# A change to a kernel

A Trainium2 kernel in Tile. Each change is traced through the code before it is run; then its result is given, and at the end why.

## The inputs

From the reference program:

~~~python
kernel_name = 'mk_hybrid_d2_jaxref_r8_54c0f6'
~~~

The reference program's inputs, by name, type and shape:

~~~text
L0_attn_a_x: float32 [4, 1024, 128]
L0_attn_a_Wqkv: float32 [128, 384]
L0_attn_a_bqkv: float32 [384]
L0_attn_a_Wo: float32 [128, 128]
L0_attn_a_bo: float32 [128]
L0_attn_b_Wqkv: float32 [128, 384]
L0_attn_b_bqkv: float32 [384]
L0_attn_b_r_sigma: float32 []
L0_attn_b_Wproj: float32 [128, 128]
L0_attn_b_bproj: float32 [128]
L0_ffn_W: float32 [8, 128, 128]
L0_ffn_b: float32 [8, 128]
L0_ffn_logits: float32 [8]
L0_ffn_u: float32 [8]
L1_attn_a_Wq: float32 [128, 128]
L1_attn_a_Wk: float32 [128, 128]
L1_attn_a_Wv: float32 [128, 128]
L1_attn_a_u: float32 [16, 8]
L1_attn_a_v: float32 [16, 8]
L1_attn_a_Wo: float32 [128, 128]
L1_attn_a_bo: float32 [128]
L1_attn_b_Wq: float32 [128, 128]
L1_attn_b_bq: float32 [128]
L1_attn_b_Wk: float32 [128, 128]
L1_attn_b_bk: float32 [128]
L1_attn_b_Wv: float32 [128, 128]
L1_attn_b_bv: float32 [128]
L1_attn_b_Wo: float32 [128, 128]
L1_attn_b_bo: float32 [128]
L1_ffn_weight: float32 [128, 128]
L1_ffn_disha: float32 [64, 128]
~~~

## The kernel

This version passes the check below. Parts that the changes do not touch are left out, as marked.

~~~python
import math
from contextlib import ExitStack
import numpy as np
import concourse.bass as bass
import concourse.tile as tile
from concourse import mybir
from concourse._compat import with_exitstack
F32 = mybir.dt.float32
F32R = mybir.dt.float32r
BF16 = mybir.dt.bfloat16
I32 = mybir.dt.int32
U32 = mybir.dt.uint32
AF = mybir.ActivationFunctionType
ALU = mybir.AluOpType
AX = mybir.AxisListType
PSUM = bass.MemoryType.PSUM
B, T, C, H, D = 4, 1024, 128, 16, 8
NT = T // 128
SCALE = 1.0 / math.sqrt(D)
NEG = -1.0e30
EPS = 1e-5
L0A, L0B, L1A, L1B = range(4)
UNITS = [(0, 0), (0, 1), (1, 0), (0, 2), (1, 1), (2, 0), (0, 3), (1, 2),
         (2, 1), (3, 0), (1, 3), (2, 2), (3, 1), (2, 3), (3, 2), (3, 3)]
NE = 6
# ... lines 26 to 34 stand in the diff
    ctx.enter_context(tc.manual_schedule())
    cp = ctx.enter_context(tc.tile_pool(name="cp", bufs=1))
    sp = ctx.enter_context(tc.tile_pool(name="sp", bufs=1))
    dp = ctx.enter_context(tc.tile_pool(name="dp", bufs=2, space=bass.MemoryType.DRAM))
    pS = ctx.enter_context(tc.tile_pool(name="pS", bufs=NS, space=PSUM))
    pM = ctx.enter_context(tc.tile_pool(name="pM", bufs=NM, space=PSUM))
    pX = ctx.enter_context(tc.tile_pool(name="pX", bufs=1, space=PSUM))
    ev = ["act"]
    def load(name, shape, src=None, dt=F32):
        t = cp.tile(shape, dt, tag=name, name=name)
        nc.sync.dma_start(t, io[name] if src is None else src)
        return t
    def bc(name, cols):
        t = cp.tile([128, cols], F32, tag=name + "_bc", name=name + "_bc")
        nc.sync.dma_start(t, io[name].partition_broadcast(128) if len(io[name].shape) == 1
                          else io[name].to_broadcast([128, cols]))
        return t
    X = [cp.tile([128, NT, C], F32, tag=f"x{b}", name=f"x{b}") for b in range(B)]
    nc.sync.dma_start(X[0], io["x"][0].rearrange("(t p) c -> p t c", p=128))
    ident = load("ident", [128, 128])
    w0a = load("w0a", [128, 384])
    b0a = load("b0a", [128, 2])
    b0av = bc("b0av", 128)
    for b in range(1, B):
# ... lines 59 to 96 stand in the diff
    w0b = load("w0b", [128, 384])
    b0b = load("b0b", [128, 2])
# ... lines 99 to 108 stand in the diff
    b1b = load("b1b", [128, 4])
    b1bv = bc("b1bv", 128)
    wo1b = load("wo1b", [128, 128])
    bo1b = bc("bo1b", 128)
    def misc():
        return pM.tile([128, 512], F32, tag="mx", name="misc")
    def evac(dst, src, bias=None):
        if ev[0] == "act":
            nc.scalar.activation(dst, src, AF.Identity, bias=0.0 if bias is None else bias, scale=1.0)
        elif bias is None:
            nc.vector.tensor_copy(dst, src)
        else:
            nc.vector.tensor_scalar(dst, src, bias, None, op0=ALU.add)
# ... lines 122 to 138 left out
    def setup_ffn():
        nc.scalar.activation(g1, lu[:, 8:16], AF.Ln)
        nc.scalar.activation(g2, g1, AF.Ln, scale=-1.0)
# ... lines 142 to 151 left out
        nc.vector.tensor_copy(gm[:, 2:3], gi[:, 0:1])
        nc.vector.tensor_copy(gm[:, 3:4], io_p)
        nc.vector.tensor_scalar(gm[:, 1:2], gm[:, 2:3], 128.0, gm[:, 3:4], op0=ALU.mult, op1=ALU.add)
# ... lines 155 to 162 stand in the diff
        m = misc()
        nc.tensor.transpose(m[:, 0:128], ww, ident)
        nc.vector.tensor_tensor(wf1, m[:, 0:128], dd, ALU.add)
    PJ = 880
    SIMPLE = [("ev", 1150), ("pool", 1250)]
    def I(fn, pe=0, post=(), dep=False):
        return fn, pe, list(post), dep
    def ln_items(x, dst):
        st = [None]
        def stats(lo):
            if lo == 0:
                st[0] = (sp.tile([128, NT, 6], F32, tag="st", bufs=2, name="st"),
                         sp.tile([128, NT, 2], F32, tag="mv", bufs=2, name="mv"))
# ... lines 176 to 187 left out
        def norm(lo):
            r = st[1]
            for t in range(lo, lo + 2):
                if ev[0] == "act":
                    nc.scalar.activation(dst[0][:, t, :], x[:, t, :], AF.Identity, bias=r[:, 1, t:t + 1],
                                         scale=r[:, 0, t:t + 1])
                else:
                    nc.vector.tensor_scalar(dst[0][:, t, :], x[:, t, :], r[:, 0, t:t + 1], r[:, 1, t:t + 1],
                                            op0=ALU.mult, op1=ALU.add)
# ... lines 197 to 208 stand in the diff
            evac(dst[0][:, 512 * c:512 * c + 512], m)
        return [I(lambda c=c: go(c), pe=460, post=[("ev", 560)], dep=c == 0) for c in (0, 1)]
    def s512(tag, dt=F32):
        return sp.tile([128, 512], dt, tag=tag, bufs=2 if tag in ("f0", "hi", "lo") else 1, name=tag)
    def split(xf, hi, scr, pat, c, rows=128):
        lo = s512("lo", F32R)
        nc.gpsimd.tensor_tensor(lo[:rows], xf, hi[:rows].bitcast(F32), ALU.subtract)
        for s, part in enumerate(pat):
            nc.sync.dma_start(scr[s][:, 512 * c:512 * c + 512],
                              (hi if part == "h" else lo)[:rows].bitcast(F32))
    def mm(dst, w, rhs):
        nc.tensor.matmul(dst, w, rhs, start=True, stop=True)
# ... lines 221 to 223 left out
        u = U()
        u.l, u.b = l, b
        return u
# ... lines 227 to 238 stand in the diff
                u.A = dp.tile([3, 128, T], F32, tag="as", bufs=2, name="as_")
                u.B = dp.tile([3, 128, T], F32, tag="bs", bufs=2, name="bs_")
                u.sd = sp.tile([128, NT, H], F32, tag="sd", bufs=1, name="sd")
                u.vs = sp.tile([128, NT, C], F32, tag="vs", bufs=1, name="vs")
        items.insert(0, I(alloc))
        def proj(w, c):
            m = misc()
            mm(m, w, xt[0][:, 512 * c:512 * c + 512])
            return m
        def simple(w, bias, scr, pat, c):
            m = proj(w, c)
            f, hi = s512("f0"), s512("hi", F32R)
            evac(f, m, bias)
            evac(hi, m, bias)
            split(f, hi, scr, pat, c)
        def vproj(w, bias, c):
            m = misc()
            for t in range(4):
                mm(m[:, 128 * t:128 * t + 128], xt[0][:, 512 * c + 128 * t:512 * c + 128 * t + 128], w)
            dst = u.V[:, 4 * c:4 * c + 4, :, 0:8]
            src = m.rearrange("p (t h d) -> p t h d", t=4, h=H)
            if bias is None:
                evac(dst, src)
            else:
                nc.vector.tensor_tensor(dst, src, bias.rearrange("p (h d) -> p h d", h=H).unsqueeze(1)
                                        .to_broadcast([128, 4, H, D]), ALU.add)
# ... lines 265 to 303 left out
        else:
# ... lines 305 to 320 left out
            if l == L1A:
                def qa(c):
                    m = proj(w1a[:, 0:128], c)
# ... lines 324 to 329 stand in the diff
                    hold["tab"] = tab(512 * c)
                def qb(c):
                    m = proj(w1a[:, 128:256], c)
                    hold["s"] = s512("f2")
                    evac(hold["s"], m, uv1a[:, 2:3])
                    rot(hold["a"], hold["s"], hold["tab"], u.A, "hlh", c, True)
# ... lines 336 to 363 stand in the diff
                    m = proj(w1b[:, 256 * k:256 * k + 128], c)
                    hold["x"] = s512("f%d" % k)
                    evac(hold["x"], m, b1b[:, 2 * k:2 * k + 1])
# ... lines 367 to 381 left out
        fq, fk, fu = FQ[ring], FK[ring], FU[ring]
# ... lines 383 to 428 left out
    NCH = {L0A: 2, L1A: 3, L1B: 2}
    def b_items(u, g, ring):
        l = u.l
# ... lines 432 to 477 stand in the diff
            m = misc()
            nc.tensor.transpose(m[0:32, 0:128], mq.rearrange("p j h t -> p (j h t)"), ident)
            hi = sp.tile([32, 128], F32R, tag="mhi", bufs=2, name="mhi")
            lo = sp.tile([32, 128], F32R, tag="mlo", bufs=2, name="mlo")
            nc.vector.tensor_scalar(hi, m[0:32, 0:128], -1.0, None, op0=ALU.mult)
            nc.vector.scalar_tensor_tensor(lo, m[0:32, 0:128], -1.0, hi.bitcast(F32), op0=ALU.mult, op1=ALU.subtract)
            ms = dp.tile([2, 32, 128], F32, tag="ms", bufs=4, name="ms")
            nc.sync.dma_start(ms[0], hi.bitcast(F32))
            nc.sync.dma_start(ms[1], lo.bitcast(F32))
            for j in range(2):
                src = ms.rearrange("s (j r) p -> s j (r p)", j=2)[:, j, :]
                nc.sync.dma_start(FQ[ring][64 * j + 32:64 * j + 34].bitcast(F32), src)
# ... lines 490 to 502 stand in the diff
        for qc in range(2):
            kts = list(range(NT))
# ... lines 505 to 513 stand in the diff
        kd = slice(128 * kt, 128 * kt + 128)
        dg = kt - 4 * qc
# ... lines 516 to 540 stand in the diff
        elif l == L1A and dg == 0:
# ... lines 542 to 562 stand in the diff
            for c in range(4):
# ... lines 564 to 584 stand in the diff
                return
            ri = sp.tile([128, 4, 4], F32, tag="ri", bufs=2, name="ri")
            if l == L1A:
# ... lines 588 to 591 left out
                ev = sp.tile([128, 4, 4, 8], F32, tag="ev", bufs=2, name="ev")
# ... lines 593 to 603 left out
    def chain_D(u):
# ... lines 605 to 610 left out
        items = []
# ... lines 612 to 619 left out
        items.append(I(lambda: badd(bo), 0, [("pool", 2400)]))
        ot_l = []
        items.append(I(lambda: ot_l.append(u.O)))
        items += tr_items(ot_l, ott)
        items += [I(lambda c=c: outp(ott, wo, c), PJ, [("dve", 640)], not c) for c in range(2)]
        xn, xt = [], []
        items += ln_items(x, xn) + tr_items(xn, xt)
        if l in (L0A, L0B):
            items.append(I(lambda: badd(bf0), 0, [("pool", 2400)]))
        items += [I(lambda c=c: outp(xt, wf, c), PJ, [("dve", 640)], not c) for c in range(2)]
        if l == L1B:
            items.append(I(lambda: nc.sync.dma_start(io["out"][b].rearrange("(t p) c -> p t c", p=128), x), 0, (),
                           True))
        return items
    us = [unit_new(l, b) for l, b in units]
    for u in us:
# ... lines 636 to 641 stand in the diff
        return "act" if free["act"] <= free["dve"] + evbias[0] else "dve"
    evbias = [0.0]
    def go(fn, pe, post, ready, m):
        ev[0] = pick_ev()
        t = max(free["pe"], ready) if pe else max(ready, free["pe"] if m != "x" else ready)
        if pe:
# ... lines 648 to 654 stand in the diff
            t = max(free[eng], t + HOP) + d
            free[eng] = t
        fn()
        return t
    def alone(v):
        return v + 1 == NQ or us[quarters[v + 1][0]].l == L0B
    csteps = []
    bsteps = []
    qinfo = {}
    cpos = 0.0
# ... lines 665 to 690 stand in the diff
    e_out = 0
    ci, chp = 0, 0
    bi_ = 0
    pend = []
    m_ready = {}
    f_ready = {}
    f_next = 0
# ... lines 698 to 703 stand in the diff
    bg_end = 0.0
    bg_last = -1e9
    chain_done = {}
    unit_avdone = {}
# ... lines 708 to 737 stand in the diff
            cand.append((r, 0, "hot"))
        cprog = csteps[ci][3] if ci < len(csteps) else cpos
        if ci < len(csteps):
# ... lines 741 to 766 stand in the diff
            fn, pe, post, dep = it
            r = start
            if dep:
                r = max(r, bg_end + HOP)
            if pe:
                r = max(r, xfree[0])
# ... lines 773 to 779 stand in the diff
        now = [c for c in cand if c[0] <= t]
        if now:
            c = min(now, key=lambda c: c[1])
# ... lines 783 to 788 stand in the diff
            if pe:
                xfree.append(e)
                xfree.pop(0)
# ... lines 792 to 813 stand in the diff
                pend.append((v, i, x, e + HOP))
                chp = 0
                ci += 1
        elif kind == "AV":
            v, i, x, r = pend.pop(0)
# ... lines 819 to 824 stand in the diff
                ev[0] = pick_ev()
                rest = norm_item(us[n], g, last)
                t2 = max(free[ev[0]], e + HOP) + 520
                free[ev[0]] = t2
                av_free = t2 + HOP
# ... lines 830 to 843 stand in the diff
                def after2(e, v=v):
                    m_ready[v] = e + 6000.0
                def after1(e, f2=f2, after2=after2):
                    hot.insert(0, (e + HOP, f2, 60, [("dve", 300)], after2))
                hot.append((e, f1, 0, [("dve", 250)], after1))
        else:
            it, start, tag = bgq.pop(0)
            fn, pe, post, dep = it
            e = go(fn, pe, post, c[0], "full" if pe else "x")
            if pe:
                free_at = free["pe"] + HOP + sum(d for eng, d in post if eng in ("ev", "dve"))
                xfree.append(free_at)
                xfree.pop(0)
            bg_end = max(bg_end, e)
            bg_last = free["pe"]
            if tag is not None:
                chain_done[tag] = bg_end
    assert ci == len(csteps) and not pend and bi_ == len(bsteps) and not hot
def _layout(i):
    def P(a, flip=False):
        a = np.asarray(a)
        lead = a.shape[:-1]
        a = a.reshape(*lead, 4, 2, 2, 8)
        if flip:
            a = a.reshape(*lead, 4, 2, 2, 2, 4)[..., ::-1, :].reshape(*lead, 4, 2, 2, 8)
        n = len(lead)
        return a.transpose(*range(n), n + 3, n, n + 2, n + 1).reshape(*lead, 128)
    cat = lambda *a: np.ascontiguousarray(np.concatenate(a, axis=-1))
    col = lambda *a: np.ascontiguousarray(np.stack(a, axis=-1))
# ... lines 873 to 877 left out
    d |= {"w0b": cat(P(W[:, :128]), P(W[:, 128:256]), W[:, 256:]),
          "b0b": col(P(bb[:128]), P(bb[128:256])), "b0bv": bb[None, 256:],
          "wo0b": i["L0_attn_b_Wproj"], "bo0b": i["L0_attn_b_bproj"][None],
          "rs": np.asarray(i["L0_attn_b_r_sigma"]).reshape(1, 1),
          "ffw": i["L0_ffn_W"].reshape(1024, 128), "ffb": i["L0_ffn_b"],
# ... lines 883 to 890 stand in the diff
    d |= {"w1b": cat(P(wq), P(wq, True), P(wk), P(wk, True), wv),
          "b1b": col(P(bq), P(bq, True), P(bk), P(bk, True)), "b1bv": i["L1_attn_b_bv"][None],
# ... lines 893 to 901 left out
    bits = (cc.view(np.uint32).astype(np.uint64) + 0x800) & 0xFFFFF000
    hi = bits.astype(np.uint32).view(f32)
# ... lines 904 to 914 stand in the diff
    import concourse.bacc as _bacc
    from concourse.bass_utils import run_bass_kernel_spmd as _run
# ... lines 917 to 927 left out
~~~

## The check

Each version is built for the chip and then run in the instruction-level simulator with its race detector on. The run must end, and the outputs must be finite and agree with the reference within bounds. A version can fail by a data race, a semaphore race, a deadlock, NaN or inf, wrong values, a read of memory that it has not written, or a refusal by the build. The simulator fills memory that was never written with NaN and refuses most reads of bytes that still belong to an earlier tile. Tile gives a tile its slot at its first write; tiles of one tag take their slots in the order in which the code first writes them, while other ready work may be reordered; a deadlock over slots is found when the kernel is built. The race detector takes semaphore waits and drains, with what follows from them, as order. Queue order serves between TensorE's matmuls and transposes, except in the row-tile case below; on another engine it does not order a compute instruction's write after an earlier compute instruction's read, whatever the distance. It also counts as data races, when nothing orders them, two engines on one PSUM bank and 32-partition quadrant, reads included; two matmuls from different row tiles of one tiling mode into one bank and quadrant; and two Pool instructions in which different Q7 cores both read or both write the same 16 partitions, the cores being counted from each operand's start partition. A wait on an engine's compute instruction covers its earlier compute instructions. Most reads of SBUF or PSUM bytes last written under another tensor's name are refused, padding included.

## Change 1, to the kernel above

~~~diff
--- before.py
+++ after.py
@@ -26,9 +26,42 @@
 NS = 3
 NM = 4
 GRP = 1
+PRJ = 0.3
+FILL = True
+FT = 0.6
+MAXF = 8
+BR = 8.0
+LEADC = 5
+KICK = True
 BGAP = 800.0
 LEAD = 9000.0
 HOP = 120.0
+class Gate:
+    P = 4096 / 1.2
+    def __init__(self):
+        self.tick, self.act, self.last, self.warm = 0, 0.0, 0.0, False
+    def at(self, t):
+        while t >= (self.tick + 1) * self.P:
+            self.warm = self.act >= (0.385 if self.warm else 0.765) * self.P
+            self.tick += 1
+            self.last, self.act = self.act, 0.0
+    def load(self, t):
+        self.at(t)
+        return (self.last + self.act) / (self.P + t - self.tick * self.P)
+    def run(self, t, ns, rows):
+        while ns > 0:
+            self.at(t)
+            d = min(ns, 214.0)
+            ns -= d
+            d *= 1.0 if self.warm else 2.0
+            end = (self.tick + 1) * self.P
+            a = min(d, end - t)
+            self.act += a * rows
+            t += d
+            if d > a:
+                self.at(t)
+                self.act += (d - a) * rows
+        return t
 @with_exitstack
 def tile_hybrid(ctx: ExitStack, tc: tile.TileContext, io: dict, units=UNITS):
     nc = tc.nc
@@ -59,38 +92,46 @@
         nc.sync.dma_start(X[b], io["x"][b].rearrange("(t p) c -> p t c", p=128))
     idb = cp.tile([128, 128], BF16, tag="idb", name="idb")
     nc.vector.tensor_copy(idb, ident)
-    sel = load("sel", [128, 36])
+    zb = cp.tile([128, 9], BF16, tag="zb", name="zb")
+    nc.vector.memset(zb, 0.0)
     ones16 = load("ones16", [128, 16])
+    k512 = cp.tile([128, 1], F32, tag="k512", name="k512")
+    npow = cp.tile([128, NT], F32, tag="npow", name="npow")
+    nc.gpsimd.memset(npow, -0.5)
     mb_a = cp.tile([128, 512], BF16, tag="mb_a", name="mb_a")
     mb_l1 = cp.tile([128, 512], BF16, tag="mb_l1", name="mb_l1")
-    nc.gpsimd.memset(mb_a, 0.0)
-    nc.gpsimd.memset(mb_l1, 0.0)
     mc_a = cp.tile([128, 128], BF16, tag="mc_a", name="mc_a")
     mc_l1 = cp.tile([128, 129], BF16, tag="mc_l1", name="mc_l1")
     mc_u = cp.tile([128, 2, 128], BF16, tag="mc_u", name="mc_u")
-    for m in (mc_a, mc_l1, mc_u):
-        nc.gpsimd.memset(m, 0.0)
-    for m, pattern, base, mult in ((mb_a[:, 0:128], [[1, 128]], 0, -1), (mb_l1[:, 128:256], [[-1, 128]], 0, 1),
-                                   (mb_l1[:, 256:384], [[1, 128]], -2, -1), (mb_l1[:, 384:385], [[0, 1]], 126, -1),
-                                   (mc_a, [[-1, 128]], 0, 1),
-                                   (mc_l1[:, 0:1], [[0, 1]], -1, 1), (mc_l1[:, 1:129], [[1, 128]], 0, -1),
-                                   (mc_u, [[0, 2], [-1, 128]], -2, 1)):
-        nc.gpsimd.affine_select(m, m, pattern=pattern, compare_op=ALU.is_ge, fill=NEG, base=base,
-                                channel_multiplier=mult)
-    npow = cp.tile([128, NT], F32, tag="npow", name="npow")
-    nc.gpsimd.memset(npow, -0.5)
+    def masks(*parts):
+        for m, pattern, base, mult in parts:
+            nc.gpsimd.affine_select(m, m, pattern=pattern, compare_op=ALU.is_ge, fill=NEG, base=base,
+                                    channel_multiplier=mult)
+    def setup_masks(l1):
+        for m in (mb_l1, mc_l1, mc_u) if l1 else (mb_a, mc_a):
+            nc.gpsimd.memset(m, 0.0)
+        if l1:
+            masks((mb_l1[:, 128:256], [[-1, 128]], 0, 1), (mb_l1[:, 256:384], [[1, 128]], -2, -1),
+                  (mb_l1[:, 384:385], [[0, 1]], 126, -1), (mc_l1[:, 0:1], [[0, 1]], -1, 1),
+                  (mc_l1[:, 1:129], [[1, 128]], 0, -1), (mc_u, [[0, 2], [-1, 128]], -2, 1))
+        else:
+            masks((mb_a[:, 0:128], [[1, 128]], 0, -1), (mc_a, [[-1, 128]], 0, 1))
     FQ = [cp.tile([128, 2, T], F32R, tag=f"fq{i}", name=f"fq{i}") for i in range(3)]
     FK = [cp.tile([128, 2, T], F32R, tag=f"fk{i}", name=f"fk{i}") for i in range(3)]
     FU = [cp.tile([128, 2, T], F32R, tag=f"fu{i}", name=f"fu{i}") for i in range(3)]
-    for t in FQ + FU:
-        nc.gpsimd.memset(t.bitcast(F32), 0.0)
-    fki = sp.tile([128, 1024], F32, tag="e", bufs=6, name="fki")
+    nc.vector.memset(FQ[0].bitcast(F32), 0.0)
+    fki = sp.tile([128, 1024], F32, tag="e", bufs=NE, name="fki")
     for j in range(2):
         nc.sync.dma_start(fki[64 * j + 32:64 * j + 64, :], io["fki"])
-    for i in range(3):
+    fk_set = set()
+    def setup_fk(i):
+        fk_set.add(i)
+        if i:
+            nc.gpsimd.memset(FQ[i].bitcast(F32), 0.0)
         for j in range(2):
+            r = slice(64 * j + 32, 64 * j + 64)
             for hp in range(2):
-                nc.vector.tensor_copy(FK[i][64 * j + 32:64 * j + 64, hp, :], fki[64 * j + 32:64 * j + 64, :])
+                nc.vector.tensor_copy(FK[i][r, hp, :], fki[r, :])
     av = cp_av = pX.tile([128, 512], F32, tag="av", name="av")
     nc.vector.memset(av, 0.0)
     wo0a = load("wo0a", [128, 128])
@@ -99,10 +140,8 @@
     wo0b = load("wo0b", [128, 128])
     b0bv, bo0a, bo0b = bc("b0bv", 128), bc("bo0a", 128), bc("bo0b", 128)
     rs = bc("rs", 1)
-    w1a = load("w1a", [128, 384])
-    w1at = load("w1at", [128, 384])
+    w1a = load("w1a", [128, 512])
     uv1a = load("uv1a", [128, 3])
-    u1a = bc("u1a", 128)
     wo1a = load("wo1a", [128, 128])
     bo1a = bc("bo1a", 128)
     w1b = load("w1b", [128, 640])
@@ -155,8 +194,8 @@
         nc.vector.tensor_copy(off, gm[:, 1:3])
         nc.gpsimd.indirect_dma_start(wf0, None, io["ffw"], bass.IndirectOffsetOnAxis(off[:, 0:1], 0))
         nc.gpsimd.indirect_dma_start(bf0, None, io["ffb"], bass.IndirectOffsetOnAxis(off[:, 1:2], 0))
-        ww = sp.tile([128, 128], F32, tag="e", bufs=6, name="ww")
-        dd = sp.tile([128, 128], F32, tag="e", bufs=6, name="dd")
+        ww = sp.tile([128, 128], F32, tag="e", bufs=NE, name="ww")
+        dd = sp.tile([128, 128], F32, tag="e", bufs=NE, name="dd")
         nc.sync.dma_start(ww, io["f1w"])
         nc.sync.dma_start(dd[0:64, :], io["f1d"])
         nc.sync.dma_start(dd[64:128, :], io["f1d"])
@@ -197,12 +236,10 @@
         return ([I(lambda t=t: stats(t), post=[("dve", 560)], dep=t == 0) for t in (0, 2, 4, 6)]
                 + [I(rstd, post=[("pool", 500), ("dve", 100)], dep=True)]
                 + [I(lambda t=t: norm(t), post=[("ev", 800)], dep=t == 0) for t in (0, 2, 4, 6)])
-    def tr_items(src, dst, pad=False):
+    def tr_items(src, dst):
         def go(c):
             if c == 0:
-                dst.append(sp.tile([128, T + 2], F32, tag="xt", bufs=2, name="xt"))
-                if pad:
-                    nc.gpsimd.memset(dst[0][:, T:T + 2], 0.0)
+                dst.append(sp.tile([128, T], F32, tag="xt", bufs=2, name="xt"))
             m = misc()
             for t in range(4):
                 nc.tensor.transpose(m[:, 128 * t:128 * t + 128], src[0][:, 4 * c + t, :], ident)
@@ -227,12 +264,12 @@
     def chain_A(u):
         l, b = u.l, u.b
         xn, xt = [], []
-        items = ln_items(X[b], xn) + tr_items(xn, xt, pad=(l == L1A))
+        items = ln_items(X[b], xn) + tr_items(xn, xt)
         def alloc():
-            u.V = sp.tile([128, NT, H, 9], F32, tag="v", bufs=2, name="v")
+            u.V = sp.tile([128, NT, H, 9], F32, tag="v", bufs=3, name="v")
             nc.gpsimd.memset(u.V[:, :, :, 8:9], 1.0)
-            u.qs = dp.tile([4, 128, T], F32, tag="qs", bufs=3, name="qs")
-            u.ks = dp.tile([4, 128, T], F32, tag="ks", bufs=3, name="ks")
+            u.qs = dp.tile([4, 128, T], F32, tag="qs", bufs=4, name="qs")
+            u.ks = dp.tile([4, 128, T], F32, tag="ks", bufs=4, name="ks")
             if l == L0B:
                 u.kn = dp.tile([2, 2, 16, T], F32, tag="kn", bufs=3, name="kn")
             if l == L1A:
@@ -324,6 +361,7 @@
                     hold["a"] = s512("f1")
                     evac(hold["a"], m, uv1a[:, 1:2])
                     f, hi = s512("f0"), s512("hi", F32R)
+                    hold["q"] = f
                     evac(f, m, uv1a[:, 0:1])
                     evac(hi, m, uv1a[:, 0:1])
                     split(f, hi, u.qs, "hlhl", c)
@@ -336,28 +374,50 @@
                     hold["tab"] = tab(T + 512 * c)
                 def qc(c):
                     rot(hold["a"], hold["s"], hold["tab"], u.B, "hlh", c, True)
-                def token(t):
+                def ka(c):
+                    m = proj(w1a[:, 256:384], c)
+                    f, hi = s512("f0"), s512("hi", F32R)
+                    evac(f, m)
+                    evac(hi, m)
+                    split(f, hi, u.ks, "hhll", c)
+                    pr = hold["pr"] = s512("f3")
+                    nc.gpsimd.tensor_tensor(pr[:, 0:511], hold["q"][:, 0:511], f[:, 1:512], ALU.mult)
+                    if c:
+                        nc.gpsimd.memset(pr[:, 511:512], 0.0)
+                        nc.gpsimd.tensor_copy(k512, f[:, 0:1])
+                    else:
+                        nc.gpsimd.tensor_tensor(pr[:, 511:512], hold["q"][:, 511:512], k512, ALU.mult)
+                def dots(c):
                     m = misc()
-                    s0 = 128 * t
-                    mm(m[:, 0:128], xt[0][:, s0:s0 + 128], w1at[:, 0:128])
-                    mm(m[:, 128:384], xt[0][:, s0 + 1:s0 + 129], w1at[:, 128:384])
-                    q = sp.tile([128, 128], F32, tag="qt", bufs=2, name="qt")
-                    nc.vector.tensor_tensor(q, m[:, 0:128], u1a, ALU.add)
-                    nc.vector.tensor_tensor(q, m[:, 128:256], q, ALU.mult)
-                    nc.vector.tensor_reduce(u.sd[:, t, :], q.rearrange("p (h d) -> p h d", h=H), AX.X, ALU.add)
-                    evac(u.vs[:, t, :], m[:, 256:384])
+                    for t in range(4):
+                        mm(m[:, 16 * t:16 * t + 16], hold["pr"][:, 128 * t:128 * t + 128], ones16)
+                    evac(u.sd[:, 4 * c:4 * c + 4, :], m[:, 0:64].rearrange("p (t h) -> p t h", t=4))
+                def values(c):
+                    m = misc()
+                    for t in range(4):
+                        mm(m[:, 128 * t:128 * t + 128], xt[0][:, 512 * c + 128 * t:512 * c + 128 * t + 128],
+                           w1a[:, 384:512])
+                    evac(u.V[:, 4 * c:4 * c + 4, :, 0:8], m.rearrange("p (t h d) -> p t h d", t=4, h=H))
+                    f = s512("f%d" % (1 + c)).rearrange("p (t c) -> p t c", t=4)
+                    evac(f, m.rearrange("p (t c) -> p t c", t=4))
+                    nc.sync.dma_start(u.vs[0:127, 4 * c:4 * c + 4, :], f[1:128])
+                    if c:
+                        nc.sync.dma_start(u.vs[127:128, 3:7, :], f[0:1])
+                        nc.sync.dma_start(u.vs[127:128, 7, :], u.A[0, 127:128, 0:128])
+                    else:
+                        nc.sync.dma_start(u.vs[127:128, 0:3, :], f[0:1, 1:4, :])
                 def last():
                     sdl = u.sd[:, NT - 1, :]
                     nc.gpsimd.affine_select(sdl, sdl, pattern=[[0, H]], compare_op=ALU.is_ge, fill=NEG,
                                             base=126, channel_multiplier=-1)
-                for c in range(2):
+                for c in (1, 0):
                     items += [I(lambda c=c: qa(c), PJ, [("ev", 1650), ("pool", 1250)], True),
-                              I(lambda c=c: simple(w1a[:, 256:384], None, u.ks, "hhll", c), PJ, SIMPLE),
+                              I(lambda c=c: ka(c), PJ, [("ev", 1100), ("pool", 2500)]),
+                              I(lambda c=c: dots(c), 380, [("ev", 110)], True),
                               I(lambda c=c: qb(c), PJ, [("ev", 600), ROT]),
                               I(lambda c=c: qc(c), 0, [ROT])]
                 for c in range(2):
-                    items.append(I(lambda c=c: vproj(w1at[:, 256:384], None, c), PJ, [("ev", 560)]))
-                items += [I(lambda t=t: token(t), 650, [("dve", 600), ("ev", 300)]) for t in range(NT)]
+                    items.append(I(lambda c=c: values(c), PJ, [("ev", 1120)]))
                 items.append(I(last, 0, [("pool", 150)], True))
             else:
                 def ra(k, c):
@@ -432,46 +492,42 @@
         F = (FQ[ring], FU[ring])
         fk = FK[ring]
         raw = [None]
-        def one(hp, qt, ci, chunk):
+        def one(hp, qt, ci, chunk, j):
             if raw[0] is None:
                 raw[0] = sp.tile([128, 2, 2, NT, NCH[l]], F32, tag="raw", bufs=2, name="raw")
                 if l == L0A:
                     nc.gpsimd.memset(raw[0], -3.0e38)
-            ps = []
             runs = []
             for i, (f, k) in enumerate(chunk):
                 if runs and runs[-1][0] == f and runs[-1][1] + runs[-1][2] == k:
                     runs[-1][2] += 1
                 else:
                     runs.append([f, k, 1, i])
-            for j in range(2):
-                ps.append(pM.tile([128, 512], F32, tag="mx", name="mx"))
+            ps = pM.tile([128, 512], F32, tag="mx", name="mx")
+            acc, w = raw[0][:, j, hp, qt, ci:ci + 1], 128 * len(chunk)
+            r = slice(64 * j, 64 * j + 64)
             for f, k, n, at in runs:
-                for j in range(2):
-                    r = slice(64 * j, 64 * j + 64)
-                    nc.tensor.matmul(ps[j][:, 128 * at:128 * (at + n)], F[f][r, hp, 128 * qt:128 * qt + 128],
-                                     fk[r, hp, 128 * k:128 * (k + n)], start=at == 0, stop=True,
-                                     skip_group_check=True)
-            for j in range(2):
-                acc, w = raw[0][:, j, hp, qt, ci:ci + 1], 128 * len(chunk)
-                if ci == 0 and l != L1B:
-                    lo = 128 if l == L1A and qt < NT - 1 else 0
-                    mk = (mb_a if l == L0A else mb_l1)[:, lo:lo + w]
-                    mx = sp.tile([128, 512], BF16, tag="scr", bufs=1, name="scr")
-                    nc.vector.tensor_tensor_reduce(mx[:, 0:w], ps[j][:, 0:w], mk, 1.0, -3.0e38, ALU.add, ALU.max, acc)
-                else:
-                    nc.vector.tensor_reduce(acc, ps[j][:, 0:w], AX.X, ALU.max)
+                nc.tensor.matmul(ps[:, 128 * at:128 * (at + n)], F[f][r, hp, 128 * qt:128 * qt + 128],
+                                 fk[r, hp, 128 * k:128 * (k + n)], start=at == 0, stop=True, skip_group_check=True)
+            if ci == 0 and l != L1B:
+                lo = 128 if l == L1A and qt < NT - 1 else 0
+                mk = (mb_a if l == L0A else mb_l1)[:, lo:lo + w]
+                mx = sp.tile([128, 512], BF16, tag="scr", bufs=1, name="scr")
+                nc.vector.tensor_tensor_reduce(mx[:, 0:w], ps[:, 0:w], mk, 1.0, -3.0e38, ALU.add, ALU.max, acc)
+            else:
+                nc.vector.tensor_reduce(acc, ps[:, 0:w], AX.X, ALU.max)
         items = []
         for hp in range(2):
             for qt in range(NT):
                 for ci, ch in enumerate(chunks_b(l, qt)):
-                    items.append((len(ch), lambda hp=hp, qt=qt, ci=ci, ch=ch: one(hp, qt, ci, ch)))
+                    for j in range(2):
+                        items.append((len(ch), lambda hp=hp, qt=qt, ci=ci, ch=ch, j=j: one(hp, qt, ci, ch, j)))
         def fin1():
             mq = sp.tile([128, 2, 2, NT], F32, tag="mq", bufs=3, name="mq")
             raw.append(mq)
             nc.vector.tensor_reduce(mq, raw[0], AX.X, ALU.max)
             if l == L1A:
-                sdq = u.sd[:, :, 4 * g:4 * g + 4].rearrange("p t (h j) -> p j h t", h=2)
+                sdq = u.sd[:, :, 4 * g:4 * g + 4].rearrange("p t (j h) -> p j h t", h=2)
                 nc.vector.tensor_tensor(mq, mq, sdq, ALU.max)
         def fin2():
             mq = raw[1]
@@ -490,13 +546,13 @@
                 if l == L1A:
                     nc.sync.dma_start(FU[ring][64 * j + 32:64 * j + 34].bitcast(F32), src)
             if l == L1A:
-                sdq = u.sd[:, :, 4 * g:4 * g + 4].rearrange("p t (h j) -> p j h t", h=2)
+                sdq = u.sd[:, :, 4 * g:4 * g + 4].rearrange("p t (j h) -> p j h t", h=2)
                 ed = sp.tile([128, 2, 2, NT], F32, tag="ed", bufs=3, name="ed")
                 nc.gpsimd.tensor_tensor(ed, sdq, mq, ALU.subtract)
                 nc.scalar.activation(ed, ed, AF.Exp, scale=SCALE)
                 u.ed[g] = ed
         return items, fin1, fin2
-    def c_steps(u, g, ring, alone):
+    def c_steps(u, g, ring):
         l = u.l
         scale = 1.0 if l == L0B else SCALE
         out = []
@@ -505,9 +561,9 @@
             if l == L0A:
                 kts = [k for k in range(NT - 1, -1, -1) if k >= 4 * qc]
             for kt in kts:
-                out.append(one_step(u, g, ring, alone, qc, kt, kt == kts[0], kt == kts[-1], scale))
+                out.append(one_step(u, g, ring, qc, kt, kt == kts[0], kt == kts[-1], scale))
         return out
-    def one_step(u, g, ring, alone, qc, kt, first, last, scale):
+    def one_step(u, g, ring, qc, kt, first, last, scale):
         l = u.l
         fq, fk, fu = FQ[ring], FK[ring], FU[ring]
         q0 = 512 * qc
@@ -516,25 +572,29 @@
         w = min(512, 128 * (dg + 1)) if l == L0A else 512
         diag = l != L1B and l != L0B and 0 <= dg < 4
         st = {}
-        def scores(pieces, ps, mk, at, order):
-            for step in order:
-                if step == "m":
-                    for j in range(2):
-                        nc.tensor.matmul(ps[j][:, at:at + mk.shape[1]], idb, mk, start=order[0] == "m", stop=True,
-                                         skip_group_check=True)
-                    continue
-                for f, h, q, a, n in pieces:
-                    for j in range(2):
-                        r = slice(64 * j, 64 * j + 64)
-                        nc.tensor.matmul(ps[j][:, a:a + n], fk[r, h, kd], f[r, h, q],
-                                         start=order[0] == "s" and a == 0, stop=True, skip_group_check=True)
-        def virt():
-            ps = [pS.tile([128, 512], F32, tag="s", name="s") for _ in range(2)]
-            e = st[2] = sp.tile([128, 2, 256], F32, tag="evt", bufs=2, name="evt")
+        def psum(from_m):
+            if from_m:
+                return pM.tile([128, 512], F32, tag="mx", name="s")
+            return pS.tile([128, 512], F32, tag="s", name="s")
+        def scores(pieces, ps, j, mk, at, mask_first):
+            def add_mask():
+                nc.tensor.matmul(ps[:, at:at + mk.shape[1]], idb, mk, start=mask_first, stop=True,
+                                 skip_group_check=True)
+            if mk is not None and mask_first:
+                add_mask()
+            r = slice(64 * j, 64 * j + 64)
+            for f, h, q, a, n in pieces:
+                nc.tensor.matmul(ps[:, a:a + n], fk[r, h, kd], f[r, h, q], start=a == 0 and not (mask_first and mk is not None),
+                                 stop=True, skip_group_check=True)
+            if mk is not None and not mask_first:
+                add_mask()
+        def virt(j, from_m):
+            ps = psum(from_m)
+            if j == 0:
+                st[2] = sp.tile([128, 2, 256], F32, tag="evt", bufs=2, name="evt")
             dq = slice(q0 + 128 * dg, q0 + 128 * dg + 128)
-            scores([(fu, h, dq, 128 * h, 128) for h in range(2)], ps, mc_u.rearrange("p a b -> p (a b)"), 0, "ms")
-            for j in range(2):
-                nc.scalar.activation(e[:, j, :], ps[j][:, 0:256], AF.Exp, scale=scale)
+            scores([(fu, h, dq, 128 * h, 128) for h in range(2)], ps, j, mc_u.rearrange("p a b -> p (a b)"), 0, j == 0)
+            nc.scalar.activation(st[2][:, j, :], ps[:, 0:256], AF.Exp, scale=scale)
         at, mk = 0, None
         if l == L0A and 0 <= dg < 4:
             at, mk = 128 * dg, mc_a
@@ -542,21 +602,20 @@
             mk = mc_l1[:, 1:129]
         elif l == L1A and 0 < dg <= 4:
             at, mk = 128 * dg - 1, mc_l1[:, 0:129 if dg < 4 else 1]
-        order = ("s", "s") if mk is None else ("sm", "ms") if l == L1A and dg < 4 else ("ms", "sm")
-        def S(hp):
-            ps = [pM.tile([128, 512], F32, tag="mx", name="s") if alone and hp
-                  else pS.tile([128, 512], F32, tag="s", name="s") for _ in range(2)]
-            e = st[hp] = sp.tile([128, 2, 512], F32, tag="e", bufs=NE, name="e")
+        def S(hp, j, from_m):
+            ps = psum(from_m)
+            if j == 0:
+                st[hp] = sp.tile([128, 2, 512], F32, tag="e", bufs=NE, name="e")
+            e = st[hp]
             nu = 128 * min(4, max(dg, 0)) if l == L1A else 0
             pieces = []
             if nu:
                 pieces.append((fu, hp, slice(q0, q0 + nu), 0, nu))
             if nu < w:
                 pieces.append((fq, hp, slice(q0 + nu, q0 + w), nu, w - nu))
-            scores(pieces, ps, mk, at, order[hp])
-            for j in range(2):
-                nc.scalar.activation(e[:, j, 0:w], ps[j][:, 0:w], AF.Exp, scale=scale)
-            if l == L1A and diag:
+            scores(pieces, ps, j, mk, at, j == 0)
+            nc.scalar.activation(e[:, j, 0:w], ps[:, 0:w], AF.Exp, scale=scale)
+            if l == L1A and diag and j:
                 d = e[:, :, 128 * dg:128 * dg + 128]
                 nc.gpsimd.tensor_tensor(d, d, st[2][:, :, 128 * hp:128 * hp + 128], ALU.add)
         def AV():
@@ -564,21 +623,22 @@
                 nc.tensor.matmul(av[32 * c:32 * c + 9, 0:w], u.V[:, kt, 4 * g + c, :], st[c // 2][:, c % 2, 0:w],
                                  start=first, stop=last, skip_group_check=True, tile_position=(0, 32 * c))
         mw = 0 if mk is None else mk.shape[1]
-        subs = [(lambda h=h: S(h), w, h, 850 if l == L1A and diag else 0, order[h], mw) for h in range(2)]
+        subs = [(lambda m, h=h, j=j: S(h, j, m), w, h, j, 850 if l == L1A and diag and j else 0, mw)
+                for h in range(2) for j in range(2)]
         if l == L1A and diag:
-            subs.insert(0, (virt, 256, 2, 0, "ms", 256))
+            subs[0:0] = [(lambda m, j=j: virt(j, m), 256, 2, j, 0, 256) for j in range(2)]
         return w, subs, AV, first, qc if last else None
     def norm_item(u, g, qc):
         l = u.l
         if g == 0 and qc == 0:
-            u.O = sp.tile([128, NT, C], F32, tag="o", bufs=2, name="o")
-        ot = sp.tile([128, 512], F32, tag="ot", bufs=2, name="ot")
+            u.O = sp.tile([128, NT, C], F32, tag="o", bufs=1, name="o")
+        ot = sp.tile([128, 512], F32, tag="ot", bufs=1, name="ot")
         evac(ot, av)
         def rest():
             m = misc()
             for t in range(4):
-                mm(m[:, 36 * t:36 * t + 36], ot[:, 128 * t:128 * t + 128], sel)
-            src = m[:, 0:144].rearrange("p (t h e) -> p t h e", t=4, h=4)
+                nc.tensor.transpose(m[:, 128 * t:128 * t + 128], ot[:, 128 * t:128 * t + 128], ident)
+            src = m.rearrange("p (t h e) -> p t h e", t=4, h=4)
             dst = u.O[:, 4 * qc:4 * qc + 4, 32 * g:32 * g + 32].rearrange("p t (h d) -> p t h d", h=4)
             if l == L0B:
                 nc.vector.tensor_copy(dst, src[:, :, :, 0:8])
@@ -636,6 +696,7 @@
         u.ed = {}
     quarters = [(n, g) for n in range(len(us)) for g in range(4)]
     NQ = len(quarters)
+    clock = Gate()
     free = {"pe": 0.0, "act": 0.0, "dve": 0.0, "pool": 0.0}
     mode = [None]
     def pick_ev():
@@ -648,7 +709,7 @@
             if mode[0] != m:
                 t += 107.0 if m == "k64" else 0.0
                 mode[0] = m
-            t += pe
+            t = clock.run(t, pe, 0.5 if m == "k64" else 1.0)
             free["pe"] = t
         for eng, d in post:
             eng = ev[0] if eng == "ev" else eng
@@ -665,26 +726,30 @@
     cstart = {}
     for v, (n, g) in enumerate(quarters):
         u = us[n]
-        st = c_steps(u, g, v % 3, alone(v))
+        st = c_steps(u, g, v % 3)
         cstart[v] = cpos
         for i, x in enumerate(st):
             csteps.append((v, i, x, cpos))
-            cpos += x[0] + (128.0 if len(x[1]) == 3 else 0.0)
+            cpos += x[0] + (128.0 if len(x[1]) == 6 else 0.0)
         if u.l != L0B:
             bi, f1, f2 = b_items(u, g, v % 3)
             qinfo[v] = [bi, f1, f2]
     cstart[NQ] = cpos
-    lead = 5 * 512.0
-    for v, (n, g) in enumerate(quarters):
-        if v in qinfo:
-            bi = qinfo[v][0]
-            lo = (cstart[v - 1] if v else 0.0) - lead
-            hi = cstart[v] - lead
-            tot = sum(b for b, _ in bi)
-            acc = 0
-            for i, (b, fn) in enumerate(bi):
-                bsteps.append((v, i, len(bi), b, fn, lo + (hi - lo) * acc / tot))
-                acc += b
+    due, end = {}, cpos
+    for v in reversed(sorted(qinfo)):
+        tot = sum(b for b, _ in qinfo[v][0])
+        end = min(end, cstart[v] - LEADC * 512.0)
+        lo = max(end - tot * 256.0 / BR, cstart[max(v - 2, 0)] if v else -1e9)
+        hi = max(end, lo)
+        acc = 0
+        due[v] = []
+        for b, fn in qinfo[v][0]:
+            due[v].append(lo + (hi - lo) * acc / tot)
+            acc += b
+        end = lo
+    for v in sorted(qinfo):
+        bi = qinfo[v][0]
+        bsteps += [(v, i, len(bi), b, fn, due[v][i]) for i, (b, fn) in enumerate(bi)]
     sfree = [0.0] * NS
     xfree = [0.0] * NM
     efree = [0.0] * NE
@@ -698,6 +763,8 @@
     c_done = {}
     av_left = {v: sum(1 for x in csteps if x[0] == v) for v in range(NQ)}
     av_free = 0.0
+    av_open = False
+    nfill = [0]
     hot = []
     fins = []
     bgq = []
@@ -708,30 +775,46 @@
     def push(items, tag=None, start=0.0):
         for k, it in enumerate(items):
             bgq.append((it, start if k == 0 else 0.0, tag if k == len(items) - 1 else None))
-    push(chain_A(us[0]), 0)
+    first = chain_A(us[0])
+    first[10:10] = [I(lambda: setup_masks(False), post=[("pool", 1500)]),
+                    I(lambda: setup_fk(0), post=[("dve", 2400)])]
+    push(first, 0)
+    for i in range(1, 3):
+        push([I(lambda i=i: setup_fk(i), post=[("dve", 2400), ("pool", 2000)])])
+    push([I(lambda: setup_masks(True), post=[("pool", 2500)])])
+    push([I(lambda t=t: nc.gpsimd.memset(t.bitcast(F32), 0.0), post=[("pool", 2000)]) for t in FU])
+    pushed = 1
+    def may_start(k):
+        l, b = units[k]
+        before = [i for i in range(k) if units[i][1] == b and units[i][0] == l - 1]
+        before += [i for i in range(k) if l == L1A and units[i][0] == l]
+        return all(i < ndone for i in before + [k - 3])
+    ndone = 0
+    if len(us) > 1 and may_start(1):
+        push(chain_A(us[1]), 1)
+        pushed = 2
     push([I(setup_ffn, 200, [("act", 1500), ("dve", 500), ("dve", 300)], False)])
-    if len(us) > 1:
-        push(chain_A(us[1]), 1)
-    pushed = 2
     norms_left = {n: 8 for n in range(len(us))}
     norm_end = {}
-    ndone = 0
     while True:
         while ndone < len(us) and norms_left[ndone] == 0:
             push(chain_D(us[ndone]), None, norm_end[ndone] + HOP)
-            if pushed < len(us):
+            ndone += 1
+            while pushed < len(us) and may_start(pushed):
                 push(chain_A(us[pushed]), pushed)
                 pushed += 1
-            ndone += 1
         while f_next < NQ:
             n, g = quarters[f_next]
-            if n not in chain_done or (f_next >= 3 and av_left[f_next - 3] > 0):
+            if n not in chain_done or f_next % 3 not in fk_set or (f_next >= 3 and av_left[f_next - 3] > 0):
                 break
             load_F(us[n], g, f_next % 3)
             extra = 4000.0 if us[n].l == L1A else 0.0
             f_ready[f_next] = max(free["pe"], chain_done[n] + 2500.0) + 7000.0 + extra
             f_next += 1
         t = free["pe"]
+        clock.at(t)
+        cold = KICK and not clock.warm
+        grp_n = 2 if cold else GRP
         cand = []
         if hot:
             r = hot[0][0]
@@ -741,26 +824,28 @@
             v, i, x, _ = csteps[ci]
             l = us[quarters[v][0]].l
             ok = (v in m_ready) if l != L0B else (v in f_ready)
-            if ok and (e_out < NE or x[1][chp][2] == 2):
-                r = max(xfree[1] if x[1][chp][2] == 1 and alone(v) else sfree[1],
-                        m_ready[v] if l != L0B else f_ready[v], free["act"] - 2200.0)
+            if ok and (e_out < NE or x[1][chp][2] == 2 or x[1][chp][3]):
+                tile_free = min(sfree[0], xfree[0]) if alone(v) else sfree[0]
+                r = max(tile_free, m_ready[v] if l != L0B else f_ready[v], free["act"] - 2200.0)
                 pr = 1 if free["act"] - t < 1100.0 else 3
+                if x[1][chp][3]:
+                    pr = min(pr, PRJ)
                 cand.append((r, pr, "S"))
         if pend:
             v, i, x, r = pend[0]
             if x[3]:
                 r = max(r, av_free)
             grp = mode[0] == "av"
-            pr = 0.5 if grp else (2 if len(pend) >= GRP or e_out >= NE - 1 or ci >= len(csteps) else 4)
-            if grp or len(pend) >= GRP or e_out >= NE - 1 or x[4] is not None or ci >= len(csteps):
+            pr = 0.5 if grp else (2 if len(pend) >= grp_n or e_out >= NE - 1 or ci >= len(csteps) else 4)
+            if grp or len(pend) >= grp_n or e_out >= NE - 1 or x[4] is not None or ci >= len(csteps):
                 cand.append((r, pr, "AV"))
             else:
                 cand.append((max(r, t + 400.0), 6, "AV"))
         if bi_ < len(bsteps):
             v, i, cnt, blk, fn, due = bsteps[bi_]
             if v in f_ready:
-                r = max(f_ready[v], xfree[1], free["dve"] - 1300.0)
-                pr = 0.4 if due <= cprog else 5
+                r = max(f_ready[v], xfree[0], free["dve"] - 1300.0)
+                pr = (0.4 if due <= cprog or i % 2 else 5) if not cold else 7
                 cand.append((r, pr, "B"))
         if bgq:
             it, start, tag = bgq[0]
@@ -773,7 +858,8 @@
             for eng, d in post:
                 if eng == "pool":
                     r = max(r, free["pool"] - 1500.0)
-            r = max(r, bg_last + BGAP)
+            if not cold:
+                r = max(r, bg_last + BGAP)
             cand.append((r, 1.2 if pe else 0.2, "bg"))
         if not cand:
             break
@@ -783,6 +869,14 @@
         else:
             c = min(cand, key=lambda c: (c[0], c[1]))
         kind = c[2]
+        n = min(int((c[0] - t) / 216.0), MAXF)
+        if FILL and n > 0 and av_open and clock.load(t) < FT:
+            free["pe"] = clock.run(t, 216.0 * n, 1.0)
+            nfill[0] += n
+            mode[0] = "k64"
+            for _ in range(n):
+                nc.tensor.matmul(av[0:9, 0:512], zb, mb_a, start=False, stop=False, skip_group_check=True,
+                                 tile_position=(0, 0))
         if kind == "hot":
             r, fn, pe, post, after = hot.pop(0)
             e = go(fn, pe, post, r, "full")
@@ -792,22 +886,23 @@
             after(e)
         elif kind == "S":
             v, i, x, _ = csteps[ci]
-            fn, w, what, pl, order, mw = x[1][chp]
+            fn, w, what, j, pl, mw = x[1][chp]
             l = us[quarters[v][0]].l
             evbias[0] = 1500.0 if l in (L1A, L1B) else -1500.0 if l == L0B else 0.0
             d = w / 1.2 + 51
-            if order == "ms":
+            from_m = alone(v) and xfree[0] < sfree[0]
+            if mw and j == 0:
                 mode[0] = "m"
-            go(fn, 2 * (216.0 * w + 214.0 * mw) / 512 + 4, [("act", d)] * 2, c[0], "k64")
-            if order == "sm":
+            go(lambda: fn(from_m), (216.0 * w + 214.0 * mw) / 512 + (54 if mw and j == 0 else 2), [("act", d)], c[0], "k64")
+            if mw and j:
                 mode[0] = "m"
             e = free["act"]
-            pool = xfree if what == 1 and alone(v) else sfree
-            pool += [e - d + HOP, e + HOP]
-            del pool[:2]
+            pool = xfree if from_m else sfree
+            pool.append(e + HOP)
+            pool.pop(0)
             if pl:
                 e = free["pool"] = max(free["pool"], e + HOP) + pl
-            if what != 2:
+            if what != 2 and j == 0:
                 e_out += 1
             chp += 1
             if chp == len(x[1]):
@@ -819,6 +914,7 @@
             w, subs, AV, first, last = x
             n, g = quarters[v]
             e = go(AV, 916.0 * w / 512, [], c[0], "av")
+            av_open = last is None
             e_out -= 2
             av_left[v] -= 1
             if last is not None:
@@ -830,14 +926,13 @@
                 def after(e, n=n):
                     norms_left[n] -= 1
                     norm_end[n] = e
-                hot.append((t2 + HOP, rest, 500, [("dve", 700)], after))
+                hot.append((t2 + HOP, rest, 470, [("dve", 700)], after))
         elif kind == "B":
             v, i, cnt, blk, fn, due = bsteps[bi_]
             d = 65 + 133.3 * blk
-            e = go(fn, 2 * 54.0 * blk, [("dve", d), ("dve", d)], c[0], "k64")
-            xfree.append(e - d + HOP)
+            e = go(fn, 54.0 * blk, [("dve", d)], c[0], "k64")
             xfree.append(e + HOP)
-            del xfree[:2]
+            xfree.pop(0)
             bi_ += 1
             if i == cnt - 1:
                 _, f1, f2 = qinfo[v]
@@ -883,8 +978,8 @@
           "logits": i["L0_ffn_logits"][None], "u": i["L0_ffn_u"][None]}
     wq, wk, wv = i["L1_attn_a_Wq"], i["L1_attn_a_Wk"], i["L1_attn_a_Wv"]
     u, v = i["L1_attn_a_u"].reshape(128), i["L1_attn_a_v"].reshape(128)
-    d |= {"w1a": cat(P(wq), P(wq, True), P(wk)), "w1at": cat(wq, wk, wv),
-          "uv1a": col(P(u), P(v), P(v, True)), "u1a": u[None],
+    d |= {"w1a": cat(P(wq), P(wq, True), P(wk), wv),
+          "uv1a": col(P(u), P(v), P(v, True)),
           "wo1a": i["L1_attn_a_Wo"], "bo1a": i["L1_attn_a_bo"][None]}
     wq, wk, wv = i["L1_attn_b_Wq"], i["L1_attn_b_Wk"], i["L1_attn_b_Wv"]
     bq, bk = i["L1_attn_b_bq"], i["L1_attn_b_bk"]
@@ -904,11 +999,6 @@
     lo = (cc - hi).astype(f32)
     d["fki"] = np.concatenate([np.ones((2, T), f32), np.zeros((6, T), f32), hi, hi, lo])
     d["ident"] = np.eye(128, dtype=f32)
-    sel = np.zeros((128, 36), f32)
-    for c in range(4):
-        for e in range(9):
-            sel[32 * c + e, 9 * c + e] = 1
-    d["sel"] = sel
     d["ones16"] = np.tile(np.eye(16, dtype=f32), (8, 1))
     return {k: np.ascontiguousarray(a) for k, a in d.items()}
 def kernel(**inputs):
~~~

### Trace

1. Hunks in order.
 - Constants and `Gate`: host-side time model only.
 - Setup: `sel` goes; `zb`, `k512` and the deferred `setup_masks` and `setup_fk` come. They touch `mb_*`, `mc_*`, `FQ`, `FK` and tag "e".
 - `w1a` grows to 512 columns; `w1at` and `u1a` go.
 - `xt` loses its pad. "v" goes to bufs 3, "qs" and "ks" to 4.
 - L1A: `ka`, `dots` and `values` replace `token`; `sd` takes permuted head order.
 - `b_items`, `S` and `virt` are split per `j`, one PSUM tile each; `from_m` picks "mx" or "s".
 - `norm_item`: transposes replace `sel`; "o" and "ot" go to bufs 1.
 - Scheduler: `due`, `may_start`, `av_open`, and filler matmuls into `av`.
 - `_layout` follows.

2. Is every deferred constant written before it is read? `load_F` for quarter f waits on `f_next % 3 not in fk_set`, and `setup_fk(i)` adds i in the call that issues the memset and copies. `FQ[0]` is zeroed during setup, before any `load_F`. `mb_a` and `mc_a` are inserted at position 10 of the first chain, ahead of `chain_done[0]`, so ahead of the first B step. The L1 masks and the three `FU` memsets sit in `bgq` ahead of `chain_A(us[1])`; `FU` matters only from unit 5, (2,0), whose chain is pushed after unit 2 completes. Queue order closes this.

3. Filler: `nc.tensor.matmul(av[0:9, 0:512], zb, mb_a, start=False, ...)`. `zb` is memset to 0, and `mb_a` holds 0 or a finite -1e30, so the products are zero. `av_open = last is None` is true only after a non-last AV, so a filler always falls inside a group.
 - Would it find a column whose bit is clear and overwrite? The first L0A step is kt 7: for qc 0 dg=7, w=512; for qc 1 dg=3, w=512. Every group starts full width, so all 512 bits are set and the filler adds zero.
 - The evacuation by ACT or DVE happens with `av_open` False. The next filler follows the next group's first AV, which waits for that read. Both kinds are TensorE with K=128 at row 0, so this is not two row tiles.

4. Scores, j=0 with a mask: the mask matmul has start=True and clears the whole bank in all four quadrants; each piece has start False, adds under the mask and overwrites elsewhere. With j=1, the a=0 piece starts, a second piece at a=nu finds clear bits and overwrites, and the mask adds onto written columns. At dg=4 the mask is column 511, width 1: in range. The Trainium skill's PSUM page gives exactly this bit behaviour. Without a mask, the a=0 piece starts the bank.

5. Subs tuples hold (fn, w, what, j, pl, mw), and the uses `[2]` and `[3]` match. L1A diagonal steps have 6 subs, as the `== 6` test expects. `e` is allocated at j=0 and counted there; j=1 is always allowed. The Pool add runs at j=1, after both exps and both `virt` halves.

6. L1A dot products. For c=1 first: `pr[:, i] = q[i]*k[i+1]` for 0..510, column 511 zeroed, and `k512` saves k at token 512. For c=0: column 511 = q[511]*k512. All 512 columns are written. "f0" has 2 slots; the q tile is last read in `ka`, before the next `qa` allocates. Contracting with `ones16` sums rows with equal p mod 16. `P` places head (g, i1, i2) at g*4 + i2*2 + i1, so each group of four is (j h), matching both changed rearranges. Pool operands are all SBUF.

7. `values`: `vs[0:127, 4c:4c+4]` comes from `f[1:128]`. Row 127 gets t 0..2 from `f[0:1, 1:4]`, t 3..6 from the second half's `f[0:1]`, and t 7 from `u.A[0,127,0:128]`. Is that last read of unwritten DRAM? `qb(0)` calls `rot` with `u.A`, before `values`; `rot`'s body is left out. All vs bytes get a writer, and that row's weight is exp of NEG, zero.

8. `norm_item`: the transpose of `ot` gives 4*4*32 = 512 columns, so src has e=32, and 0:8 reads as before. Rows of `av` outside 9 per quadrant come from the memset to 0.0, so no NaN enters the transpose.

9. Space per partition: "v" +4608, `w1a` +512, "f3" at most +2048, small tiles under 100. Removed: "o" 4096, "ot" 2048, `w1at` 1536, "qt" 1024, `u1a` 512, `sel` 144. That is about 7.3 KB against 9.4 KB: no growth.

10. Slots of "e": `fki` holds one until `setup_fk(2)`, and `ww` and `dd` need two in `setup_ffn`, now behind `chain_A(us[1])`. Could six live `e` tiles block them? After chain 0, the first S waits for f_ready (about 9.5 us), 144 blocks of B at 133 ns (about 19 us) plus their fixed cost, then 6 us. While cold, background items skip BGAP and outrank B at priority 7. So `fki` is released early and `setup_ffn` probably precedes S. Even later, three "s" banks and GRP=1 keep `e_out` near 4 when warm. Not excluded, but unlikely.

11. "o" with bufs 1: unit n+1's first `rest` writes O, so `chain_D(n)`'s two transposes must be issued earlier. They are the fourth and fifth items or so of the chain; about eight 1.9 us steps (15 us) stand before that norm. After unit 0 the queue holds D0, A2, A3, roughly 60 items against a unit of roughly 70 us, so D1 could find a leftover of A3. The margin is thin and rests on the time model.

12. `may_start`: `k - 3` done guards three "v" slots; an earlier L1A unit done guards `sd` and `vs`. D(n) is pushed before the chain that reads its X. Every unit becomes eligible by the time all its predecessors are done, so the loop does not stall.

13. Data paths, masks and indices all close. The riskiest new access is the filler into the open `av` group, closed by `av_open = last is None` and zero `zb`. The remaining risk is a slot cycle on "o", possible but not shown. The forecast is a pass, with deadlock as the alternative.

Verdict before the run: it passes the check (chance of passing: 66 in 100).

### Result

The version deadlocked.

~~~text
DeadlockException: Deadlock detected!
Tile o_31984 (needed by I-32017, InstTensorTensor from kernel.py::658) is waiting for a slot of tag 'o' (without tag= or offset=, a tile's tag is its name) of pool 'sp' (bufs=1); all of that tag's slots are held by o_29095.
Tile mx_32063 (needed by I-32064, InstMatmult from kernel.py::510) is waiting for a slot of tag 'mx' (without tag= or offset=, a tile's tag is its name) of pool 'pM' (bufs=4); all of that tag's slots are held by mx_32021, mx_32032, mx_32036, mx_32053.
If the tiles on a line above must be live at the same time, raise bufs= for their tag or give some of them another tag.
  line 1014, in kernel: with tile.TileContext(nc) as tc:
~~~

## Trying a fix

Step 11 of the trace found it: `o_31984` is the next unit's output, held back because `o_29095` keeps the one "o" slot until the transposes of `chain_D`. Those wait in `bgq`, and TensorE stops earlier at `I-32064` for `mx_32063`. A repair can issue them before the next unit's first `rest`.

~~~diff
--- before.py
+++ after.py
@@ -682,4 +682,5 @@
         items.append(I(lambda: ot_l.append(u.O)))
         items += tr_items(ot_l, ott)
+        items.append(I(lambda: u.o_read.append(1)))
         items += [I(lambda c=c: outp(ott, wo, c), PJ, [("dve", 640)], not c) for c in range(2)]
         xn, xt = [], []
@@ -695,4 +696,5 @@
     for u in us:
         u.ed = {}
+        u.o_read = []
     quarters = [(n, g) for n in range(len(us)) for g in range(4)]
     NQ = len(quarters)
@@ -765,4 +767,5 @@
     av_free = 0.0
     av_open = False
+    norm_n = -1
     nfill = [0]
     hot = []
@@ -862,4 +865,6 @@
                 r = max(r, bg_last + BGAP)
             cand.append((r, 1.2 if pe else 0.2, "bg"))
+        if 0 < ndone <= norm_n and not us[ndone - 1].o_read:
+            cand = [c for c in cand if c[2] == "bg"]
         if not cand:
             break
@@ -928,4 +933,5 @@
                     norm_end[n] = e
                 hot.append((t2 + HOP, rest, 470, [("dve", 700)], after))
+                norm_n = n
         elif kind == "B":
             v, i, cnt, blk, fn, due = bsteps[bi_]
~~~

Once a unit's first half is evacuated, only `bgq` items may be issued until both transposes of the previous `O` stand in the program, so `rest` can no longer wait on a later TensorE instruction. `chain_D` is pushed before that point, so the queue holds the marker. No on-chip space is added. Risks are an "e" or "ot" cycle that this one hid, and wrong values in changed code that no run has yet reached. Chance of passing: 77 in 100.

The patched version passed the check.

The run confirms that neither slot wait remains; the patched version was not run on a chip. The patch cures the fault, and `bufs=1` stays. It orders more than the fault needs: score, B, AV and the other `hot` items are also issued only after the backlog ahead of the transposes, although it is only the first `rest` that makes the first write of the new O. "`chain_D` is pushed before that point" is not assured; `0 < ndone <= norm_n` handles a later push. "ot", also at `bufs=1`, still rests on `hot` coming first.

## Why change 1 failed

One slot is freed only after all accessors of its tile, so the first write of the new O waits for the transposes of the old one. Here those transposes stand behind `I-32064` on TensorE. That matmul waits for an "mx" slot, and the four tiles that hold the slots are numbered after the blocked write `I-32017`. It follows that their reads on VectorE stand behind that write, which closes the cycle. Issuing the transposes before the write opens it. Before the change, `bufs=2` on "o" left a slot for the next unit, although `chain_D` was appended to the end of `bgq` then too.

On a chip. The build stops while the instructions are being ordered, so no program exists and nothing reaches a chip.

The trace in hindsight. Step 11 reached the right place, then left it as "The margin is thin and rests on the time model", and step 13 called the cycle "possible but not shown".

The printed numbers give no ground for relying on the margin. `bg_last + BGAP` counts 800 ns from the modelled TensorE time at the last background item. While the modelled TensorE is warm and busy, such items come at least 800 ns apart, so the step's own 15 us admits about 19. One L1A `chain_A` alone has 9 + 2 + 1 + 13 = 25 items, about 20 us. How many items stood ahead of the transposes in the failing build is not printed. `hot` items meanwhile have priority 0 against 0.2 or 1.2 for "bg". No line of the failing version makes the first `rest` wait for the previous unit's transposes.

Step 12's "the loop does not stall" covers only the Python loop, not the slot order it emits. The place of the two transposes as "fourth and fifth" cannot be confirmed, because lines of `chain_D` are left out. The patched version passes with "o" still at one slot, so the order of emission was enough to mend. Which pair of units was involved is not printed.

To carry over. When a change lowers a tag to `bufs=1`, find the line that forces the old tile's last reader to be emitted before the new tile's first write. Under `tc.manual_schedule()`, a reader emitted later is safe only if neither it nor anything ahead of it on its engine waits, directly or through a slot, for that write. A priority queue with modelled times is no such line, and its backlog should be counted against the spacing rule.
